# A change to a kernel

A Trainium2 kernel in raw Bass. Each change is traced through the code before it is run; then its result is given, and at the end why.

## The inputs

The reference program's inputs, by name, type and shape:

~~~text
L0_attn_x: float32 [4, 2048, 512]
L0_attn_w_qkv: float32 [1536, 512]
L0_attn_w_out: float32 [512, 512]
L0_attn_b_out: float32 [512]
L0_attn_random_features: float32 [64, 32]
L0_ffn_W_fc: float32 [2048, 512]
L0_ffn_ln_w: float32 [2048]
L0_ffn_ln_b: float32 [2048]
L0_ffn_W_proj: float32 [512, 2048]
~~~

## The kernel

This version passes the check below. Parts that the changes do not touch are left out, as marked.

~~~python
from contextlib import ExitStack
import numpy as np
import concourse.bass as bass
from concourse import mybir
F32 = mybir.dt.float32
F16 = mybir.dt.float16
BF16 = mybir.dt.bfloat16
I32 = mybir.dt.int32
ALU = mybir.AluOpType
ACT = mybir.ActivationFunctionType
AX = mybir.AxisListType
ABSMAX = bass.bass_isa.ReduceOp.max
P = 128
D = 512
KD = D // P
HEADS = 16
DH = D // HEADS
NF = 64
HID = 2048
NJ = HID // P
B, SEQ = 4, 2048
TOK = 512
SUB = TOK // P
TB = SEQ // TOK
PAIRS = HEADS // 2
SLOTS = 5
XS = 2 * KD * TOK
LN_EPS = 1e-5
VC = 65
GAMMA_EPS = 1e-6
DEN_EPS = 1e-6
X_UP = 2.0 ** 8
W_UP = 2.0 ** 8
# ... lines 34 to 36 left out
G_UP = 2.0 ** 5
# ... lines 38 to 41 left out
    for part in range(2):
# ... lines 43 to 48 left out
    pick = np.zeros((6, 2 * P), np.float32)
# ... lines 50 to 52 left out
def build_program(nc, x, w_qkv, w_out, b_out, rf, w_fc, ln_w, ln_b, w_proj, c_ident, c_sel, c_heads, c_pick, out):
# ... lines 54 to 56 left out
    with ExitStack() as ctx:
        def sb(name, shape, dt):
            return ctx.enter_context(nc.sbuf_tensor(name, shape, dt))
        def sem(name):
            return ctx.enter_context(nc.semaphore(name))
        xT = sb("xT", [P, SLOTS * XS], F16)
        wqkv = sb("wqkv", [P, 2, KD, 3 * D], F16)
        wo = sb("wo", [P, 2, KD, D], F16)
        wfc = sb("wfc", [P, KD, HID], BF16)
        wpj = sb("wpj", [P, NJ, D], BF16)
        S = sb("S", [P, TB * SUB * D], F32)
        A_bc = sb("A_bc", [P, D], F32)
        B_bc = sb("B_bc", [P, D], F32)
        bo_h = sb("bo_h", [P, D], F32)
        rfb = sb("rfb", [P, 2, 4 * NF], F16)
        nsel = sb("nsel", [P, PAIRS, P], BF16)
        heads16 = sb("heads16", [P, 2 * KD], F16)
        ident16 = sb("ident16", [P, P], F16)
        ident32 = sb("ident32", [P, P], F32)
        ones16 = sb("ones16", [P, 2], F16)
        wn = sb("wn", [P, NJ], F32)
        sc = sb("sc", [P, 16], F32)
        S_W, S_O, S_RF, S_E, S_NK, S_NS, S_CO, S_CR = range(8)
        col = lambda i: sc[:, i:i + 1]
        ARENA = 37376
        arena = sb("arena", [P, ARENA // 4], F32)
        def at(off, n, dt=F32):
            size = 4 if dt in (F32, I32) else 2
            v = arena[:, off // 4:(off + n * size) // 4]
            return v if dt == F32 else v.bitcast(dt)
        R = 0
# ... lines 88 to 96 left out
        KVQ = 16640
        qkT = at(KVQ, 2 * KD * TOK, F16).rearrange("p (a g n) -> p a g n", a=2, g=KD)
        sqL = at(KVQ + 8192, 2 * TOK).rearrange("p (a n) -> p a n", a=2)
        sqh = at(KVQ + 12288, KD * TOK, F16).rearrange("p (g n) -> p g n", g=KD)
        sql = at(KVQ + 16384, KD * TOK, F16).rearrange("p (g n) -> p g n", g=KD)
        gbuf = at(KVQ, 2 * TOK).rearrange("p (a n) -> p a n", a=2)
        accg = at(KVQ + 4096, TOK)
# ... lines 104 to 115 stand in the diff
            "p a (g n) -> p a g n", g=KD)
        yb = xat
        xhl = sb("xhl", [P, 2, 2, D], F16)
        kvs = sb("kvs", [P, PAIRS * P], F32)
        th = kvs[:, 0:D]
        kvb = sb("kvb", [P, PAIRS, P], F32)
        xres = kvb[:, :, :].rearrange("p a b -> p (a b)").rearrange("p (a n) -> p a n", a=2)
# ... lines 123 to 129 left out
        mhalf = sb("mhalf", [P, SUB], F32)
# ... lines 131 to 137 left out
        e2 = sb("e2", [P, SUB], F32)
        mm = sb("mm", [P, SUB], F32)
# ... lines 140 to 163 stand in the diff
        small = ps[2]
        proj = ps[3:5]
        feat = ps[5:7]
# ... lines 167 to 179 stand in the diff
        pe_t, t_ev = sem("pe_t"), sem("t_ev")
        p_full, p_free = sem("p_full"), sem("p_free")
        a_hi, a_sq, g_sqh, v_sql = sem("a_hi"), sem("a_sq"), sem("g_sqh"), sem("v_sql")
        pe_ssq, v_ssb, v_rt1, v_root, v_nk = sem("pe_ssq"), sem("v_ssb"), sem("v_rt1"), sem("v_root"), sem("v_nk")
        f_full, f_free, a_kp = sem("f_full"), sem("f_free"), sem("a_kp")
        pe_kv, v_kvz, v_kva = sem("pe_kv"), sem("v_kvz"), sem("v_kva")
        v_kvb0 = sem("v_kvb0")
        v_nh, v_nl, pe_nt, v_nt = sem("v_nh"), sem("v_nl"), sem("pe_nt"), sem("v_nt")
        pe_att, a_dn, v_num = sem("pe_att"), sem("a_dn"), sem("v_num")
        v_dt, v_rt, v_rr, g_mul, g_ah, v_al = (sem("v_dt"), sem("v_rt"), sem("v_rr"), sem("g_mul"), sem("g_ah"),
                                               sem("v_al"))
        pe_fc, a_g, g_free, a_gsq = sem("pe_fc"), sem("a_g"), sem("g_free"), sem("a_gsq")
        v_gh, v_gl, v_accs, g_accg = sem("v_gh"), sem("v_gl"), sem("v_accs"), sem("g_accg")
        pe_dn, a_yb, v_aph, v_apl, pe_st = sem("pe_dn"), sem("a_yb"), sem("v_aph"), sem("v_apl"), sem("pe_st")
        v_st, v_s3, v_s4, v_s5, g_rs, v_fr = (sem("v_st"), sem("v_s3"), sem("v_s4"), sem("v_s5"), sem("g_rs"),
                                              sem("v_fr"))
        v_y1, v_y, a_th, v_u, g_us, g_o = sem("v_y1"), sem("v_y"), sem("a_th"), sem("v_u"), sem("g_us"), sem("g_o")
        xr_in, o_out = sem("xr_in"), sem("o_out")
        sp_own, pe_own, a_own, g_own, v_own = sem("sp_own"), sem("pe_own"), sem("a_own"), sem("g_own"), sem("v_own")
        block = ctx.enter_context(nc.Block())
        def snap(engine, value):
            return value if isinstance(value, int) else engine.snap(value)
        def settle(engine, own):
            engine.sem_inc(own, 1)
        PU, FU = 64, 66
# ... lines 205 to 225 stand in the diff
                sp.dma_start(xln, x_v[ds(src, 1)].rearrange("a p s d -> p (a s) d")).then_inc(x_in, 16)
            def ffn_io(n):
                for s in range(SUB):
                    sp.wait_ge(g_o, 4 * n + s + 1)
                    settle(sp, sp_own)
                    sp.wait_ge(xr_in, 64 * n + 16 * s)
                    sp.dma_start(xres[:, s % 2, :], x_v[ds(n, 1), :, s, :].rearrange(
                        "a p d -> p (a d)")).then_inc(xr_in, 16)
                    if s:
                        sp.wait_ge(g_o, 4 * n + s + 2)
                        sp.dma_start(out_v[ds(n, 1), :, s - 1, :].rearrange("a p d -> p (a d)"),
                                     yb[:, s - 1, :]).then_inc(o_out, 16)
                sp.wait_ge(g_o, 4 * n + 4 + 2)
# ... lines 239 to 246 stand in the diff
                ffn_io(n0)
                if not last:
# ... lines 249 to 255 stand in the diff
            sp.wait_ge(o_out, 64 * B * TB)
        @block.tensor
# ... lines 258 to 273 stand in the diff
                for a in range(2):
                    for k in range(KD):
                        i = nc.tensor.transpose(t16[:, a * KD + k, :], xhl[:, s % 2, a, k * P:(k + 1) * P],
                                                ident16[:, :])
                i.then_inc(pe_t, 1)
# ... lines 279 to 282 left out
            def project_T(u, off, first, groups=range(KD), banks=None):
                for g in groups:
                    if banks is not None and g < 2:
                        pe.wait_ge(a_yb, banks + g + 1)
                    pe.wait_ge(p_free, u + g + 1)
                    o = proj[g % 2][:, :]
                    for i, (wa, xa) in enumerate(((0, 0), (0, 1), (1, 0))):
                        for k in range(KD):
                            c0 = first + g * P
                            ins = mm(o, wqkv[:, wa, k, c0:c0 + P], xmov(off, xa, k), i == 0 and k == 0,
                                     i == 2 and k == KD - 1)
                    ins.then_inc(p_full, 1)
            def project_v(u, off, s):
                pe.wait_ge(p_free, u + 4 + s + 1)
                o = proj[s % 2][:, :]
                for i, (wa, xa) in enumerate(((0, 0), (1, 0), (0, 1))):
                    for k in range(KD):
                        ins = mm(o, xT[:, ds(off + (xa * KD + k) * TOK + s * P, P)], wqkv[:, wa, k, 2 * D:3 * D],
                                 i == 0 and k == 0, i == 2 and k == KD - 1)
                ins.then_inc(p_full, 1)
            def square_sums(h4, r):
                pe.wait_ge(v_sql, h4 + 4 + 2)
                pe.wait_ge(v_ssb, r)
                for s in range(SUB):
                    for g in range(KD):
                        o = small[:, s * HEADS + g * 4:s * HEADS + g * 4 + 4]
                        mm(o, sqh[:, g, s * P:(s + 1) * P], heads16[:, 0:4], True, False)
                        ins = mm(o, sql[:, g, s * P:(s + 1) * P], heads16[:, 4:8], False, True)
# ... lines 311 to 399 left out
            def up(g0, off, j, i):
                pe.wait_ge(a_g, g0 + 1)
                for k in range(KD):
                    for a in range(2):
                        ins = mm(feat[i][:, :], wfc[:, k, ds(j * P, P)], xmov(off, a, k), k == 0 and a == 0,
                                 k == KD - 1 and a == 1)
                ins.then_inc(pe_fc, 1)
            def down_step(g0, n, j, i, first=False, last=False):
                pe.wait_ge(v_gl, g0 + 1 + 2)
                for s in range(SUB):
# ... lines 410 to 412 left out
                    ins = mm(down[s][:, :], gl[:, i, s * P:(s + 1) * P], wpj[:, ds(j, 1), :], False, last)
                ins.then_inc(pe_dn, 1)
            def ffn_sums(n):
                pe.wait_ge(v_apl, 2 * n + 2)
                pe.wait_ge(v_st, 2 * n)
                for s in range(SUB):
                    for q in range(2):
                        o = small[:, 2 * s + q:2 * s + q + 1]
                        mm(o, accp[:, 2 * q, s * P:(s + 1) * P], ones16[:, 0:1], True, False)
                        ins = mm(o, accp[:, 2 * q + 1, s * P:(s + 1) * P], ones16[:, 0:1], False, True)
                ins.then_inc(pe_st, 1)
            def ffn_tile(n, off, noff, first, last):
# ... lines 425 to 431 left out
                with pe.Fori(1, NJ // 2 - 1) as jj:
# ... lines 433 to 435 left out
                        down_step(g0 + j + i, n, j + i, i)
                for i in range(2):
# ... lines 438 to 448 stand in the diff
                    project_T(u, off, D, (1, 2, 3), banks=4 * n)
                    pe.wait_ge(a_yb, 4 * n + 4)
# ... lines 451 to 456 stand in the diff
                for s in (2, 3):
                    project_v(u, off, s)
                for s in range(SUB):
# ... lines 460 to 471 stand in the diff
                with pe.Fori(1, TB - 1) as t:
                    n = snap(pe, b * TB + t)
                    q_tile(b, t, n, snap(pe, b * PU + 28 + t * 8), snap(pe, b * FU + 34 + t * 8),
                           snap(pe, (n % SLOTS) * XS), snap(pe, ((n + 1) % SLOTS) * XS), False)
# ... lines 476 to 479 left out
                pe.wait_ge(f_free, FU * b + FU + 2)
# ... lines 481 to 485 left out
                pe.wait_ge(p_free, PU * b + PU + 2)
                pe.wait_ge(v_num, 32 * b + 32 + 2)
                pe.wait_ge(a_dn, 32 * b + 32 + 2)
                ffn_tile(n0, off0, snap(pe, ((n0 + 1) % SLOTS) * XS), True, False)
                with pe.Fori(1, TB - 1) as t:
                    n = snap(pe, b * TB + t)
                    ffn_tile(n, snap(pe, (n % SLOTS) * XS), snap(pe, ((n + 1) % SLOTS) * XS), False, False)
                ffn_tile_last = snap(pe, (n3 % SLOTS) * XS)
                ffn_tile(n3, ffn_tile_last, None, False, True)
                if last:
# ... lines 496 to 502 stand in the diff
        @block.scalar
# ... lines 504 to 526 stand in the diff
                act.wait_ge(p_full, u + g + 1)
                A(qkT[:, 0, g, :], proj[g % 2][:, :], ACT.Copy, scale=QK_DOWN).then_inc(a_hi, 1)
                act.wait_ge(v_sql, h4 + g + 1)
                A(sqL[:, g % 2, :], proj[g % 2][:, :], ACT.Square, scale=SQ_DOWN).then_inc(a_sq, 1)
            def exp_k(n, f, s, h):
                act.wait_ge(f_free, f + 2 * s + h + 3)
                v = kp[:, s % 2, h * D:(h + 1) * D]
                A(v, v, ACT.Exp, scale=col(S_E)).then_inc(a_kp, 1)
            def exp_q(n, f, p):
                act.wait_ge(f_full, f + p + 1)
                act.wait_ge(pe_att, 8 * n + p + 1)
                A(qp[:, p % 2, :], feat[p % 2][:, :], ACT.Exp, scale=col(S_E)).then_inc(f_free, 1)
            def denominators(n, p):
                act.wait_ge(pe_att, 8 * n + p + 1 + 2)
                if p % 2 == 0:
                    act.wait_ge(g_mul, 4 * n + p // 2 + 1)
# ... lines 543 to 557 left out
            def gelu_step(g0, i):
# ... lines 559 to 564 left out
                A(gsq[:, i, :], gbuf[:, i, :], ACT.Square).then_inc(a_gsq, 1)
            def tanh_step(e):
# ... lines 567 to 569 left out
                A(th, yb[:, ds(e % 4, 1), :].rearrange("p a d -> p (a d)"), ACT.Tanh, scale=0.5).then_inc(a_th, 1)
            def results(n, last):
                act.wait_ge(o_out, 64 * n)
                for s in ((2, 3, 0, 1) if last else range(SUB)):
                    act.wait_ge(pe_dn, 16 * n + 16 + 2)
                    A(yb[:, s, :], down[s][:, :], ACT.Copy).then_inc(a_yb, 1)
            def ffn_tile(n, prev, last):
                g0 = snap(act, 16 * n)
                with act.Fori(0, 2) as q:
                    for i in range(6):
                        gelu_step(g0 + 6 * q + 2 + i, i % 2)
                        if prev and i in (3, 5):
                            tanh_step(4 * n - 4 + 2 * q + i // 4)
# ... lines 583 to 589 stand in the diff
                    act.wait_ge(v_gl, 16 * n + 2)
                    act.wait_ge(g_accg, 16 * n + 2)
                    act.wait_ge(v_accs, 16 * n + 2)
                    act.wait_ge(a_gsq, 16 * n)
                for g in range(KD):
                    split_high(u, 32 * b + 4 * t, g, f)
                    if after_ffn and g:
                        tanh_step(4 * n - 4 + g - 1)
                    if not after_ffn and g == 2:
                        normalise(n + 1, 0)
                if after_ffn:
                    tanh_step(4 * n - 1)
# ... lines 602 to 613 stand in the diff
                with act.Fori(1, TB - 1) as t:
                    q_tile(b, t, snap(act, b * TB + t), snap(act, b * PU + 28 + t * 8), snap(act, b * FU + 34 + t * 8),
# ... lines 616 to 620 left out
                ffn_tile(n0, False, False)
                with act.Fori(1, TB - 1) as t:
                    ffn_tile(snap(act, b * TB + t), True, False)
                ffn_tile(n3, True, True)
                if last:
                    for q in range(SUB):
# ... lines 627 to 633 stand in the diff
        @block.gpsimd
# ... lines 635 to 646 stand in the diff
            def split_x(m, s):
                pool.wait_ge(pe_t, 4 * m + s + 1)
                pool.wait_ge(ln_xn, 4 * m + s + 1)
                settle(pool, g_own)
                g.tensor_scalar(xhl[:, s % 2, 0, :], xln[:, s, :], 1.0, 0.0, ALU.mult, ALU.add).then_inc(ln_hi, 1)
                pool.wait_ge(ln_hi, 4 * m + s + 1)
                g.tensor_tensor(xhl[:, s % 2, 1, :], xln[:, s, :], xhl[:, s % 2, 0, :],
                                ALU.subtract).then_inc(ln_lo, 1)
            def square_high(h4, r, gg):
# ... lines 656 to 658 left out
                g.tensor_scalar(sqh[:, gg, :], sqL[:, gg % 2, :], 1.0 / SQ_LIFT, 0.0, ALU.mult,
                                ALU.add).then_inc(g_sqh, 1)
            def attention_high(n, gg):
                pool.wait_ge(v_rr, 4 * n + gg + 1)
                pool.wait_ge(v_num, 8 * n + 2 * gg + 2 + 2)
# ... lines 664 to 695 left out
            def first_sum(n, g0):
                pool.wait_ge(a_g, g0 + 3)
                pool.wait_ge(v_apl, 2 * n)
                settle(pool, g_own)
                g.tensor_scalar(accg, gbuf[:, 0, :], 1.0, 0.0, ALU.mult, ALU.add).then_inc(g_accg, 1)
# ... lines 701 to 703 left out
            def ffn_tile(n, prev):
# ... lines 705 to 709 left out
                with pool.Fori(0, 2) as q:
                    for i in range(6):
                        sum_step(g0 + 6 * q + 2 + i, i % 2)
                        if prev and i in (3, 5):
                            finish(4 * n - 4 + 2 * q + i // 4)
                for i in range(2):
                    sum_step(g0 + NJ - 2 + i, i)
# ... lines 717 to 723 stand in the diff
                    ffn_root(n - 1)
                    pool.wait_ge(pe_st, n)
                    settle(pool, g_own)
                for gg in range(KD):
                    square_high(h4, r, gg)
                    if after_ffn and gg:
                        finish(4 * n - 4 + gg - 1)
                if after_ffn:
# ... lines 732 to 742 stand in the diff
                q_tile(b, TB - 1, n3, False, True)
                ffn_tile(n0, False)
                with pool.Fori(1, TB) as t:
                    ffn_tile(snap(pool, b * TB + t), True)
                if last:
                    ffn_root(n3)
                    for q in range(SUB):
# ... lines 750 to 756 stand in the diff
        @block.vector
        def _(dve):
            v = nc.vector
            steps = [0]
            def then(ins):
# ... lines 762 to 835 stand in the diff
                    v.bn_stats(bst[:, s, :], xln[:, s, :]).then_inc(ln_st, 1)
                for s in range(SUB):
# ... lines 838 to 841 left out
                v.tensor_scalar(ve[:, :], mv[:, :, 1], LN_EPS, None, ALU.add).then_inc(ln_ve, 1)
            def x_scales(m):
                dve.wait_ge(ln_rstd, m + 1)
                v.tensor_scalar(xsc[:, :], rstd[:, :], X_UP, None, ALU.mult).then_inc(ln_sc, 1)
                v.scalar_tensor_tensor(xnb[:, :], mv[:, :, 0], -X_UP, rstd[:, :], ALU.mult, ALU.mult).then_inc(ln_sc, 1)
            def xT_out(m, soff, s):
# ... lines 848 to 857 stand in the diff
                                       ALU.subtract).then_inc(p_free, 1)
            def square_low(h4, g):
                dve.wait_ge(g_sqh, h4 + g + 1)
                v.scalar_tensor_tensor(sql[:, g, :], sqh[:, g, :], -SQ_LIFT, sqL[:, g % 2, :], ALU.mult,
                                       ALU.add).then_inc(v_sql, 1)
            def sums_out(r):
                dve.wait_ge(pe_ssq, r + 1)
                v.tensor_scalar(ssb[:, :], small[:, 0:SUB * HEADS], 2.0 ** -100, None, ALU.max).then_inc(v_ssb, 1)
            def roots(r):
# ... lines 867 to 869 left out
                dve.wait_ge(v_ssb, r + 1)
# ... lines 871 to 898 left out
            def add_kv(n, first):
                dve.wait_ge(pe_kv, 4 * n + 4 + 4)
                dve.wait_ge(v_kva, 2 * n)
                for j in range(2):
                    w = kvs[0:VC, j * D:(j + 1) * D]
                    if first:
                        v.tensor_copy(w, kvbank[j][0:VC, :]).then_inc(v_kva, 1)
                    else:
                        v.tensor_tensor(w, kvbank[j][0:VC, :], w, ALU.add).then_inc(v_kva, 1)
# ... lines 908 to 1038 left out
            def ffn_tile(n, prev, stats=False):
# ... lines 1040 to 1060 left out
                                silu_rows(4 * n - 4 + r, r)
                if stats:
# ... lines 1063 to 1069 stand in the diff
                h4 = 32 * b + 4 * t
                soff = snap(dve, ((n + 1) % SLOTS) * XS)
                e = 4 * n - 4
                if after_ffn:
                    split_sums(n - 1)
# ... lines 1075 to 1081 stand in the diff
                else:
                    x_stats(n + 1)
                for g in range(KD):
                    if after_ffn and g > 1:
# ... lines 1086 to 1117 left out
                v.tensor_scalar(nk[:, :], rsb[:, :], col(S_NK), None, ALU.mult).then_inc(v_nk, 1)
                v_out(n, u, 3)
                dve.wait_ge(v_nk, n + 1)
                for s in range(SUB):
# ... lines 1122 to 1133 stand in the diff
                           False, False)
                t = TB - 1
                q_tile(b, t, n3, snap(dve, b * PU + 28 + t * 8), snap(dve, b * FU + 34 + t * 8), False, True)
                attention_low(n3, 3)
                for s in range(SUB):
                    out_rows(snap(dve, b * PU + 60), 3 * SUB * D, s)
# ... lines 1140 to 1143 left out
                if last:
# ... lines 1145 to 1148 left out
                    for q in range(SUB):
                        y_rows(16 * b + 12 + q, q, n3 + 1)
# ... lines 1151 to 1157 stand in the diff
def bcast(ap, n):
    return ap.unsqueeze(len(ap.shape)).broadcast_to([*ap.shape, n])
# ... lines 1160 to 1182 left out
~~~

## The check

Each version is built for the chip and then run in the instruction-level simulator with its race detector on. The run must end, and the outputs must be finite and agree with the reference within bounds. A version can fail by a data race, a semaphore race, a deadlock, NaN or inf, wrong values, a read of memory that it has not written, or a refusal by the build. The simulator fills memory that was never written with NaN and refuses most reads of bytes that still belong to an earlier tile.

## Change 1, to the kernel above

~~~diff
--- before.py
+++ after.py
@@ -104,12 +104,6 @@
         accs = at(KVQ + 6144, TOK)
         gsq = sqL
         accp = sqh
-        stage_qkv = at(0, KD * 3 * D).rearrange("p (k n) -> p k n", k=KD)
-        stage_wo = at(24576, KD * D).rearrange("p (k n) -> p k n", k=KD)
-        neg_pj = at(0, NJ * D, BF16).rearrange("p (j n) -> p j n", j=NJ)
-        stage_fc = S[:, :].rearrange("p (k n) -> p k n", k=KD)
-        stage_pj = xT[:, XS:].bitcast(F32).rearrange("p (j n) -> p j n", j=NJ)
-        neg_fc = wpj[:, :, :].rearrange("p j n -> p (j n)").rearrange("p (k n) -> p k n", k=KD)
         xln = S[:, 0:SUB * D].rearrange("p (s n) -> p s n", s=SUB)
         xat = sb("xat", [P, SUB, D], F32)
         attT = xat[:, :, :].bitcast(F16).rearrange("p (a b) n -> p a (b n)", a=2).rearrange(
@@ -140,24 +134,29 @@
         fv = sb("fv", [P, SUB], F32)
         frs = sb("frs", [P, SUB], F32)
         fr = sb("fr", [P, SUB], F32)
+        region = [S[:, (c + 1) * SUB * D:(c + 2) * SUB * D] for c in range(3)] + [
+            xat[:, :, :].rearrange("p s n -> p (s n)")]
         mx = sb("mx", [P, 4], F32)
+        mq = sb("mq", [P, 3], F32)
         gm = sb("gm", [P, 4], F32)
         pw = sb("pw", [P, 4], F32)
         ip = sb("ip", [P, 4], F32)
-        gpart = xhl[:, 1, 0, 0:4 * NJ].bitcast(F32).rearrange("p (a n) -> p a n", a=2)
         gsum = sb("gsum", [P, 2], F32)
         thr = sb("thr", [P, 2], F32)
         nthr = sb("nthr", [P, 2], F32)
-        ones32 = xhl[:, 0, 0, 0:2 * P].bitcast(F32)
-        lnwb = yb[:, 0, 0:2 * NJ].rearrange("p (a j) -> p a j", a=2)
-        lnr = yb[:, 0, 64:64 + 4 * NJ].rearrange("p (a j) -> p a j", a=4)
-        lnp = yb[:, 0, 128:128 + 4 * NJ].bitcast(BF16)[:, 0:6 * NJ].rearrange("p (j c) -> p j c", c=6)
-        rfT = yb[:, 0, 256:256 + NF]
-        heads32 = yb[:, 0, 384:392]
-        junk = yb[:, 1:3, :]
-        ab6 = yb[0:6, 3, :]
-        pick = xhl[0:6, 1, 1, :].bitcast(F32).rearrange("p (a n) -> p a n", a=2)
-        sel32 = kvb
+        ones32 = sb("ones32", [P, P], F32)
+        flat = kvb[:, :, :].rearrange("p a b -> p (a b)")
+        ab6 = flat[0:6, 0:D]
+        pick = flat[0:6, D:D + 2 * P].rearrange("p (a n) -> p a n", a=2)
+        lnwb = flat[:, 768:768 + 2 * NJ].rearrange("p (a j) -> p a j", a=2)
+        lnr = flat[:, 800:800 + 2 * NJ].rearrange("p (a j) -> p a j", a=2)
+        lnp = flat[:, 832:832 + 3 * NJ].bitcast(BF16).rearrange("p (j c) -> p j c", c=6)
+        heads32 = flat[:, 880:880 + 2 * KD]
+        gpart = flat[:, 896:896 + 2 * NJ].rearrange("p (a n) -> p a n", a=2)
+        sel32 = at(KVQ + 16384, PAIRS * P).rearrange("p (a b) -> p a b", a=PAIRS)
+        rfT = at(R, NF)
+        ternary = (wfc[:, :, :].rearrange("p k n -> p (k n)"), wpj[:, :, :].rearrange("p j n -> p (j n)"))
+        RG = SUB * D
         ps = [ctx.enter_context(nc.psum_tensor(f"bank{i}", [P, 512], F32)) for i in range(8)]
         kvbank = ps[0:2]
         attbank = ps[0:2]
@@ -167,13 +166,13 @@
         tbank = ps[7]
         down = [ps[0], ps[1], ps[3], ps[4]]
         t16 = tbank[:, :].bitcast(F16).rearrange("p (a n) -> p a n", n=P)
-        ld_qkv, ld_wo, ld_fc, ld_pj = sem("ld_qkv"), sem("ld_wo"), sem("ld_fc"), sem("ld_pj")
-        ld_small = sem("ld_small")
+        ld = [sem(f"ld_region{c}") for c in range(4)]
+        ld_small, ld_rest = sem("ld_small"), sem("ld_rest")
         v_set = sem("v_set")
         g_const = sem("g_const")
         v_max, g_max, v_scale = sem("v_max"), sem("g_max"), sem("v_scale")
         a_gpart, v_gsum, pe_gsum, v_thr = sem("a_gpart"), sem("v_gsum"), sem("pe_gsum"), sem("v_thr")
-        a_whi, v_neg = sem("a_whi"), sem("v_neg")
+        a_whi, v_wlo, g_neg, v_tern = sem("a_whi"), sem("v_wlo"), sem("g_neg"), sem("v_tern")
         pe_ab, v_ab, pe_abc, v_abc = sem("pe_ab"), sem("v_ab"), sem("pe_abc"), sem("v_abc")
         x_in, ln_st, ln_mv, ln_ve, ln_rstd = sem("x_in"), sem("ln_st"), sem("ln_mv"), sem("ln_ve"), sem("ln_rstd")
         ln_sc, ln_xn, ln_hi, ln_lo = sem("ln_sc"), sem("ln_xn"), sem("ln_hi"), sem("ln_lo")
@@ -205,21 +204,23 @@
         ROOT_STEPS = 11
         @block.sync
         def _(sp):
-            sp.dma_start(stage_qkv, w_qkv.rearrange("(k p) n -> p k n", p=P)).then_inc(ld_qkv, 16)
-            sp.dma_start(stage_wo, w_out.rearrange("(k p) n -> p k n", p=P)).then_inc(ld_wo, 16)
-            sp.dma_start(ident32[:, :], c_ident).then_inc(ld_small, 16)
-            sp.dma_start(heads32, c_heads).then_inc(ld_small, 16)
-            sp.dma_start(sel32[:, :, :], c_sel.rearrange("p (a b) -> p a b", a=PAIRS)).then_inc(ld_small, 16)
+            for dst, src in ((ident32[:, :], c_ident), (heads32, c_heads), (lnwb[:, 0, :], ln_w),
+                             (lnwb[:, 1, :], ln_b)):
+                sp.dma_start(dst, src).then_inc(ld_small, 16)
             for h in range(4):
                 sp.dma_start(rfT[h * DH:(h + 1) * DH, :], rf).then_inc(ld_small, 16)
-            sp.dma_start(lnwb[:, 0, :], ln_w).then_inc(ld_small, 16)
-            sp.dma_start(lnwb[:, 1, :], ln_b).then_inc(ld_small, 16)
-            sp.dma_start(bo_h[:, :], b_out.rearrange("(a d) -> a d", a=1).partition_broadcast(P)).then_inc(ld_small, 16)
-            sp.dma_start(pick, c_pick.rearrange("q (a p) -> q a p", a=2)).then_inc(ld_small, 16)
-            sp.dma_start(stage_fc, w_fc.rearrange("(k p) n -> p k n", p=P)).then_inc(ld_fc, 16)
-            sp.dma_start(stage_pj, w_proj.rearrange("(j p) n -> p j n", p=P)).then_inc(ld_pj, 16)
-            sp.wait_ge(v_neg, 2)
             sp.dma_start(xln, x_v[0]).then_inc(x_in, 16)
+            for c in (1, 2, 0):
+                sp.dma_start(region[c].rearrange("p (k n) -> p k n", k=KD), w_qkv[:, c * D:(c + 1) * D].rearrange(
+                    "(k p) n -> p k n", p=P)).then_inc(ld[c], 16)
+            sp.dma_start(region[3].rearrange("p (k n) -> p k n", k=KD),
+                         w_out.rearrange("(k p) n -> p k n", p=P)).then_inc(ld[3], 16)
+            sp.dma_start(sel32, c_sel.rearrange("p (a b) -> p a b", a=PAIRS)).then_inc(ld_rest, 16)
+            sp.dma_start(bo_h[:, :], b_out.rearrange("(a d) -> a d", a=1).partition_broadcast(P)).then_inc(ld_rest, 16)
+            sp.dma_start(pick, c_pick.rearrange("q (a p) -> q a p", a=2)).then_inc(ld_rest, 16)
+            for i, c in enumerate((1, 2, 0, 3)):
+                sp.wait_ge(v_wlo, i + 1)
+                sp.dma_start(region[c], w_fc[c * P:(c + 1) * P, :]).then_inc(ld[c], 16)
             def load_x(m):
                 src = snap(sp, m % (B * TB))
                 sp.wait_ge(ln_lo, 4 * m)
@@ -239,8 +240,6 @@
                 sp.dma_start(out_v[ds(n, 1), :, SUB - 1, :].rearrange("a p d -> p (a d)"),
                              yb[:, SUB - 1, :]).then_inc(o_out, 16)
             def row(b, last):
-                with sp.Fori(1, TB) as t:
-                    load_x(snap(sp, b * TB + t + 1))
                 sp.wait_ge(pe_att, 32 * b + 32 + 2)
                 settle(sp, sp_own)
                 n0 = snap(sp, b * TB)
@@ -249,7 +248,17 @@
                     load_x(snap(sp, n0 + TB + 1))
                 with sp.Fori(1, TB) as t:
                     ffn_io(snap(sp, b * TB + t))
-            load_x(1)
+                if not last:
+                    with sp.Fori(1, TB) as t:
+                        load_x(snap(sp, n0 + TB + t + 1))
+            for t in range(TB):
+                load_x(t + 1)
+                if t == 1:
+                    for c in range(4):
+                        sp.wait_ge(v_tern, c + 1)
+                        sp.dma_start(region[c].rearrange("p (j n) -> p j n", j=4), w_proj[4 * c * P:4 * (c + 1) * P, :]
+                                     .rearrange("(j p) n -> p j n", p=P)).then_inc(ld[c], 16)
+            sp.wait_ge(v_abc, 2)
             with sp.Fori(0, B - 1) as b:
                 row(b, False)
             row(B - 1, True)
@@ -258,16 +267,20 @@
         def _(pe):
             def mm(o, lhsT, rhs, start, stop, **kw):
                 return nc.tensor.matmul(o, lhsT, rhs, start=start, stop=stop, skip_group_check=True, **kw)
-            pe.wait_ge(g_const, 1)
-            pe.wait_ge(v_gsum, 2)
-            mm(small[:, 0:2], ones32, gsum[:, :], True, True).then_inc(pe_gsum, 1)
-            pe.wait_ge(v_neg, 4)
-            for j in range(NJ):
-                i = mm(feat[1][0:6, :], lnp[:, j, :], wpj[:, j, :], j == 0, j == NJ - 1)
-            i.then_inc(pe_ab, 1)
-            pe.wait_ge(v_ab, 1)
-            for h in range(2):
-                mm(proj[h][:, :], pick[:, h, :], ab6, True, True).then_inc(pe_abc, 1)
+            def weight_mean(q):
+                pe.wait_ge(g_const, 1)
+                pe.wait_ge(v_gsum, q + 1)
+                mm(small[:, 80 + q:81 + q], ones32[:, :], gsum[:, q:q + 1], True, True).then_inc(pe_gsum, 1)
+            def layer_norm_rows():
+                pe.wait_ge(v_tern, 8)
+                pe.wait_ge(v_ssb, TB)
+                for j in range(NJ):
+                    i = mm(small[0:6, :], lnp[:, j, :], wpj[:, j, :], j == 0, j == NJ - 1)
+                i.then_inc(pe_ab, 1)
+                for h in range(2):
+                    pe.wait_ge(v_ab if h == 0 else v_abc, 1)
+                    mm(small[:, :], pick[:, h, :], ab6, True, True).then_inc(pe_abc, 1)
+                pe.wait_ge(v_abc, 2)
             def transpose_x(m, s):
                 pe.wait_ge(ln_lo, 4 * m + s + 1)
                 pe.wait_ge(t_ev, 4 * m + s)
@@ -438,11 +451,13 @@
                     if not last:
                         up(g0 + NJ + i, noff, i, i)
                     down_step(g0 + NJ - 2 + i, n, NJ - 2 + i, i, last=i == 1)
-            def kv_tile(b, t, n, after_ffn=False):
+            def kv_tile(b, t, n, after_ffn=False, setup=None):
                 u = snap(pe, b * PU + t * 8)
                 f = snap(pe, b * FU + t * 8)
                 off = snap(pe, (n % SLOTS) * XS)
                 pe.wait_ge(t_ev, 4 * n + 4)
+                if setup == 0:
+                    pe.wait_ge(v_wlo, 1)
                 if after_ffn:
                     project_T(u, off, D, (0,), banks=4 * n)
                     ffn_sums(n - 1)
@@ -451,6 +466,8 @@
                     pe.wait_ge(v_st, 2 * n)
                 else:
                     project_T(u, off, D)
+                if setup == 0:
+                    pe.wait_ge(v_wlo, 2)
                 for s in range(2):
                     project_v(u, off, s)
                 square_sums(32 * b + 4 * t, 8 * b + t)
@@ -460,12 +477,12 @@
                     for h in range(2):
                         k_features(f, s, h)
                     transpose_x(n + 1, s)
+                    if setup in (0, 2) and s == SUB - 1:
+                        weight_mean(setup // 2)
                     if s:
                         kv_sums(n, u, s - 1)
                 kv_sums(n, u, SUB - 1)
             def row(b, last):
-                with pe.Fori(1, TB) as t:
-                    kv_tile(b, t, snap(pe, b * TB + t))
                 n0 = snap(pe, b * TB)
                 q_tile(b, 0, n0, snap(pe, b * PU + 32), snap(pe, b * FU + 34), snap(pe, (n0 % SLOTS) * XS),
                        snap(pe, ((n0 + 1) % SLOTS) * XS), True)
@@ -496,7 +513,11 @@
                     ffn_sums(n3)
                 else:
                     kv_tile(snap(pe, b + 1), 0, snap(pe, n0 + TB), after_ffn=True)
-            kv_tile(0, 0, 0)
+                    with pe.Fori(1, TB) as t:
+                        kv_tile(snap(pe, b + 1), t, snap(pe, n0 + TB + t))
+            for t in range(TB):
+                kv_tile(0, t, t, setup=t)
+            layer_norm_rows()
             with pe.Fori(0, B - 1) as b:
                 row(b, False)
             row(B - 1, True)
@@ -504,23 +525,22 @@
         def _(act):
             def A(o, i, f, **kw):
                 return nc.scalar.activation(o, i, f, **kw)
-            act.wait_ge(v_scale, 1)
-            A(wqkv[:, 0, :, :], stage_qkv, ACT.Copy, scale=col(S_W)).then_inc(a_whi, 1)
-            A(wo[:, 0, :, :], stage_wo, ACT.Copy, scale=col(S_O)).then_inc(a_whi, 1)
-            for q, (stage, l) in enumerate(((stage_fc, ld_fc), (stage_pj, ld_pj))):
-                act.wait_ge(l, 16)
-                flat = stage.rearrange("p a n -> p (a n)")
-                for c in range(NJ):
-                    if NJ * q + c >= 2:
-                        act.wait_ge(a_gpart, NJ * q + c - 1)
-                    A(junk[:, c % 2, :], flat[:, c * D:(c + 1) * D], ACT.Abs,
-                      accum_out=gpart[:, q, c:c + 1]).then_inc(a_gpart, 1)
             def normalise(m, s):
                 act.wait_ge(ln_sc, 2 * m + 2)
                 A(xln[:, s, :], xln[:, s, :], ACT.Identity, scale=xsc[:, s:s + 1],
                   bias=xnb[:, s:s + 1]).then_inc(ln_xn, 1)
+            def weight_sums(q, c):
+                act.wait_ge(ld[c], 16 * (2 + q))
+                for i in range(4):
+                    j = 4 * c + i
+                    A(ternary[q][:, j * D:(j + 1) * D], region[c][:, i * D:(i + 1) * D], ACT.Abs,
+                      accum_out=gpart[:, q, j:j + 1]).then_inc(a_gpart, 1)
             for s in range(SUB):
                 normalise(0, s)
+            act.wait_ge(v_scale, 1)
+            for c in (1, 2, 0, 3):
+                w, k = (wqkv[:, 0, :, c * D:(c + 1) * D], S_W) if c < 3 else (wo[:, 0, :, :], S_O)
+                A(w, region[c].rearrange("p (k n) -> p k n", k=KD), ACT.Copy, scale=col(k)).then_inc(a_whi, 1)
             def split_high(u, h4, g, fwait=None):
                 if fwait is not None and g == 0:
                     act.wait_ge(f_full, fwait)
@@ -583,7 +603,7 @@
                 for i in range(2 if last else 4):
                     gelu_step(g0 + NJ - 2 + i, i % 2)
                 results(n, last)
-            def kv_tile(b, t, n, after_ffn=False):
+            def kv_tile(b, t, n, after_ffn=False, setup=None):
                 u = snap(act, b * PU + t * 8)
                 f = snap(act, b * FU + t * 8)
                 if after_ffn:
@@ -602,12 +622,15 @@
                     normalise(n + 1, 0)
                 for s in range(1, SUB):
                     normalise(n + 1, s)
+                if setup in (0, 2):
+                    weight_sums(setup // 2, 0)
+                    weight_sums(setup // 2, 1)
                 for s in range(SUB):
                     for h in range(2):
                         exp_k(n, f, s, h)
+                    if setup in (0, 2) and s < 2:
+                        weight_sums(setup // 2, 2 + s)
             def row(b, last):
-                with act.Fori(1, TB) as t:
-                    kv_tile(b, t, snap(act, b * TB + t))
                 n0 = snap(act, b * TB)
                 n3 = snap(act, b * TB + TB - 1)
                 q_tile(b, 0, n0, snap(act, b * PU + 32), snap(act, b * FU + 34), True, False)
@@ -627,7 +650,10 @@
                         tanh_step(16 * b + 12 + q)
                 else:
                     kv_tile(snap(act, b + 1), 0, snap(act, n0 + TB), after_ffn=True)
-            kv_tile(0, 0, 0)
+                    with act.Fori(1, TB) as t:
+                        kv_tile(snap(act, b + 1), t, snap(act, n0 + TB + t))
+            for t in range(TB):
+                kv_tile(0, t, t, setup=t)
             with act.Fori(0, B - 1) as b:
                 row(b, False)
             row(B - 1, True)
@@ -635,12 +661,10 @@
         def _(pool):
             g = nc.gpsimd
             g.memset(mhalf[:, :], -0.5)
-            g.memset(ones32, 1.0)
+            g.memset(ones32[:, :], 1.0)
             g.memset(rfb[:, :, :], 0.0)
             g.memset(nrm[:, :, :], 0.0)
             g.memset(ones16[:, :], 1.0).then_inc(g_const, 1)
-            pool.wait_ge(v_max, 4)
-            g.partition_all_reduce(gm[:, :], mx[:, :], P, ABSMAX).then_inc(g_max, 1)
             def rsqrt_x(m):
                 pool.wait_ge(ln_ve, m + 1)
                 g.tensor_tensor(rstd[:, :], ve[:, :], mhalf[:, :], ALU.pow).then_inc(ln_rstd, 1)
@@ -717,7 +741,9 @@
             rsqrt_x(0)
             for s in range(SUB):
                 split_x(0, s)
-            def kv_tile(b, t, n, after_ffn=False):
+            pool.wait_ge(v_max, 6)
+            g.partition_all_reduce(gm[:, :], mx[:, :], P, ABSMAX).then_inc(g_max, 1)
+            def kv_tile(b, t, n, after_ffn=False, setup=None):
                 h4, r = 32 * b + 4 * t, 8 * b + t
                 rsqrt_x(n + 1)
                 if after_ffn:
@@ -732,11 +758,15 @@
                     finish(4 * n - 1)
                 for s in range(SUB):
                     split_x(n + 1, s)
+                if setup in (0, 2):
+                    q = setup // 2
+                    pool.wait_ge(v_thr, q + 1)
+                    for c in range(4):
+                        g.tensor_scalar(ternary[q][:, c * RG:(c + 1) * RG], region[c], nthr[:, q:q + 1], None,
+                                        ALU.is_lt).then_inc(g_neg, 1)
             def row(b, last):
                 n0 = snap(pool, b * TB)
                 n3 = snap(pool, b * TB + TB - 1)
-                with pool.Fori(1, TB) as t:
-                    kv_tile(b, t, snap(pool, b * TB + t))
                 q_tile(b, 0, n0, True, False)
                 with pool.Fori(1, TB - 1) as t:
                     q_tile(b, t, snap(pool, b * TB + t), False, False)
@@ -750,7 +780,11 @@
                         finish(16 * b + 12 + q)
                 else:
                     kv_tile(snap(pool, b + 1), 0, snap(pool, n0 + TB), after_ffn=True)
-            kv_tile(0, 0, 0)
+                    with pool.Fori(1, TB) as t:
+                        kv_tile(snap(pool, b + 1), t, snap(pool, n0 + TB + t))
+            for t in range(TB):
+                kv_tile(0, t, t, setup=t)
+            pool.wait_ge(v_tern, 8)
             with pool.Fori(0, B - 1) as b:
                 row(b, False)
             row(B - 1, True)
@@ -762,74 +796,22 @@
                 steps[0] += 1
                 ins.then_inc(v_set, 1)
                 dve.wait_ge(v_set, steps[0])
-            for s_, k_ in ((p_free, 2), (f_free, 2), (v_sql, 2), (pe_kv, 4), (pe_att, 2), (v_num, 2), (a_dn, 2),
-                           (g_mul, 2), (a_g, 2), (v_gl, 2), (g_accg, 2), (v_accs, 2), (a_yb, 4), (pe_t, 2),
-                           (pe_dn, 2), (g_o, 2)):
-                dve.sem_inc(s_, k_)
-            v.memset(mx[:, :], 0.0)
-            dve.wait_ge(ld_small, 16 * 11)
-            v.tensor_copy(ident16[:, :], ident32[:, :])
-            then(v.tensor_copy(heads16[:, :], heads32))
-            v.tensor_reduce(mx[:, 2:3], rfT, AX.X, ALU.max, apply_absolute_value=True).then_inc(v_max, 1)
-            v.tensor_reduce(mx[:, 3:4], lnwb[:, 0, :], AX.X, ALU.max, apply_absolute_value=True).then_inc(v_max, 1)
-            dve.wait_ge(ld_qkv, 16)
-            v.tensor_reduce(mx[:, 0:1], stage_qkv.rearrange("p k n -> p (k n)"), AX.X, ALU.max,
-                            apply_absolute_value=True).then_inc(v_max, 1)
-            dve.wait_ge(ld_wo, 16)
-            v.tensor_reduce(mx[:, 1:2], stage_wo.rearrange("p k n -> p (k n)"), AX.X, ALU.max,
-                            apply_absolute_value=True).then_inc(v_max, 1)
-            dve.wait_ge(g_max, 1)
-            then(v.tensor_scalar(pw[:, :].bitcast(I32), gm[:, :].bitcast(I32), 0x7F800000, None, ALU.bitwise_and))
-            then(v.tensor_scalar(pw[:, :], pw[:, :], 2.0 ** -100, None, ALU.max))
-            then(v.reciprocal(ip[:, :], pw[:, :]))
-            v.tensor_scalar(col(S_W), ip[:, 0:1], W_UP, None, ALU.mult)
-            v.tensor_scalar(col(S_O), ip[:, 1:2], W_UP, None, ALU.mult)
-            v.tensor_scalar(col(S_RF), ip[:, 2:3], W_UP, None, ALU.mult)
-            v.scalar_tensor_tensor(col(S_E), pw[:, 0:1], 2.0 ** -16, pw[:, 2:3], ALU.mult, ALU.mult)
-            v.tensor_scalar(col(S_NK), ip[:, 2:3], 2.0 ** 19, None, ALU.mult)
-            v.tensor_scalar(col(S_NS), ip[:, 2:3], -(2.0 ** 13), None, ALU.mult)
-            v.scalar_tensor_tensor(col(S_CO), pw[:, 0:1], 2.0 ** -14, pw[:, 1:2], ALU.mult, ALU.mult)
-            v.tensor_scalar(col(S_CR), pw[:, 3:4], 1.0 / G_UP, None, ALU.mult)
-            then(v.tensor_scalar(wn[:, :], lnwb[:, 0, :], ip[:, 3:4], G_UP, ALU.mult, ALU.mult))
-            v.tensor_scalar(nsel[:, :, :], sel32[:, :, :], col(S_NS), None, ALU.mult)
-            v.tensor_scalar(bo_h[:, :], bo_h[:, :], 0.5, None, ALU.mult).then_inc(v_scale, 1)
-            then(v.tensor_copy(lnr[:, 0, :], wn[:, :]))
-            then(v.tensor_copy(lnr[:, 1, :], lnwb[:, 1, :]))
-            for part in range(3):
-                for q in range(2):
-                    then(v.tensor_copy(lnp[:, :, 3 * q + part], lnr[:, q, :]))
-                    if part < 2:
-                        then(v.tensor_tensor(lnr[:, q, :], lnr[:, q, :], lnp[:, :, 3 * q + part], ALU.subtract))
-            for h in range(4):
-                r = slice(h * DH, (h + 1) * DH)
-                ins = v.tensor_scalar(rfb[r, 0, h * NF:(h + 1) * NF], rfT[r, :], sc[r, S_RF:S_RF + 1], None, ALU.mult)
-            then(ins)
-            for h in range(4):
-                r = slice(h * DH, (h + 1) * DH)
-                v.scalar_tensor_tensor(rfb[r, 1, h * NF:(h + 1) * NF], rfT[r, :], sc[r, S_RF:S_RF + 1],
-                                       rfb[r, 0, h * NF:(h + 1) * NF], ALU.mult, ALU.subtract)
-            for i, (w, stage, c) in enumerate(((wqkv, stage_qkv, S_W), (wo, stage_wo, S_O))):
-                dve.wait_ge(a_whi, i + 1)
-                then(v.scalar_tensor_tensor(w[:, 1, :, :].rearrange("p k n -> p (k n)"),
-                                            stage.rearrange("p k n -> p (k n)"), col(c),
-                                            w[:, 0, :, :].rearrange("p k n -> p (k n)"), ALU.mult, ALU.subtract))
-            for q in range(2):
-                dve.wait_ge(a_gpart, NJ * (q + 1))
-                v.tensor_reduce(gsum[:, q:q + 1], gpart[:, q, :], AX.X, ALU.add).then_inc(v_gsum, 1)
-            dve.wait_ge(pe_gsum, 1)
-            then(v.tensor_scalar(thr[:, :], small[:, 0:2], 1.0 / (HID * D), GAMMA_EPS, ALU.mult, ALU.add))
-            then(v.tensor_scalar(nthr[:, :], thr[:, :], -0.5, None, ALU.mult))
-            then(v.tensor_scalar(thr[:, :], thr[:, :], 0.5, None, ALU.mult))
-            for q, (stage, neg, w) in enumerate(((stage_fc, neg_fc, wfc), (stage_pj, neg_pj, wpj))):
-                v.tensor_scalar(neg, stage, nthr[:, q:q + 1], None, ALU.is_lt).then_inc(v_neg, 1)
-                dve.wait_ge(v_neg, 2 * q + 1)
-                v.scalar_tensor_tensor(w[:, :, :], stage, thr[:, q:q + 1], neg, ALU.is_gt,
-                                       ALU.subtract).then_inc(v_neg, 1)
-            dve.wait_ge(pe_ab, 1)
-            v.tensor_copy(ab6, feat[1][0:6, :]).then_inc(v_ab, 1)
-            for h, dst in enumerate((A_bc, B_bc)):
-                dve.wait_ge(pe_abc, h + 1)
-                v.tensor_copy(dst[:, :], proj[h][:, :]).then_inc(v_abc, 1)
+            def threshold(q):
+                dve.wait_ge(pe_gsum, q + 1)
+                t, nt = thr[:, q:q + 1], nthr[:, q:q + 1]
+                then(v.tensor_scalar(t, small[:, 80 + q:81 + q], 1.0 / (HID * D), GAMMA_EPS, ALU.mult, ALU.add))
+                then(v.tensor_scalar(t, t, 0.5, None, ALU.mult))
+                v.tensor_scalar(nt, t, -1.0, None, ALU.mult).then_inc(v_thr, 1)
+            def make_ternary(q, c):
+                dve.wait_ge(g_neg, 4 * q + c + 1)
+                w = ternary[q][:, c * RG:(c + 1) * RG]
+                v.scalar_tensor_tensor(w, region[c], thr[:, q:q + 1], w, ALU.is_gt, ALU.subtract).then_inc(v_tern, 1)
+            def layer_norm_rows():
+                dve.wait_ge(pe_ab, 1)
+                v.tensor_copy(ab6, small[0:6, :]).then_inc(v_ab, 1)
+                for h, dst in enumerate((A_bc, B_bc)):
+                    dve.wait_ge(pe_abc, h + 1)
+                    v.tensor_copy(dst[:, :], small[:, :]).then_inc(v_abc, 1)
             def x_stats(m):
                 dve.wait_ge(x_in, 16 * m + 16)
                 for s in range(SUB):
@@ -848,10 +830,67 @@
                 dve.wait_ge(pe_t, 4 * m + s + 1 + 2)
                 dst = xT[:, ds(soff, XS)].rearrange("p (a n) -> p a n", n=TOK)[:, :, s * P:(s + 1) * P]
                 v.tensor_scalar(dst, t16, 1.0, None, ALU.mult).then_inc(t_ev, 1)
+            for s_, k_ in ((p_free, 2), (f_free, 2), (v_sql, 2), (pe_kv, 4), (pe_att, 2), (v_num, 2), (a_dn, 2),
+                           (g_mul, 2), (a_g, 2), (v_gl, 2), (g_accg, 2), (v_accs, 2), (a_yb, 4), (pe_t, 2),
+                           (pe_dn, 2), (g_o, 2)):
+                dve.sem_inc(s_, k_)
+            dve.wait_ge(ld_small, 16 * 8)
+            v.tensor_copy(ident16[:, :], ident32[:, :])
+            then(v.tensor_copy(heads16[:, :], heads32))
             x_stats(0)
-            x_scales(0)
+            v.tensor_reduce(mx[:, 2:3], rfT, AX.X, ALU.max, apply_absolute_value=True).then_inc(v_max, 1)
+            v.tensor_reduce(mx[:, 3:4], lnwb[:, 0, :], AX.X, ALU.max, apply_absolute_value=True).then_inc(v_max, 1)
+            for i, c in enumerate((1, 2, 0, 3)):
+                dve.wait_ge(ld[c], 16)
+                dst = mq[:, i:i + 1] if c < 3 else mx[:, 1:2]
+                ins = v.tensor_reduce(dst, region[c], AX.X, ALU.max, apply_absolute_value=True)
+                if i == 0:
+                    ins.then_inc(v_max, 1)
+                    x_scales(0)
+                elif i < 3:
+                    then(ins)
+                else:
+                    ins.then_inc(v_max, 1)
+            dve.wait_ge(v_max, 4)
+            v.tensor_reduce(mx[:, 0:1], mq[:, :], AX.X, ALU.max).then_inc(v_max, 2)
             for s in range(SUB):
                 xT_out(0, 0, s)
+            dve.wait_ge(g_max, 1)
+            then(v.tensor_scalar(pw[:, :].bitcast(I32), gm[:, :].bitcast(I32), 0x7F800000, None, ALU.bitwise_and))
+            then(v.tensor_scalar(pw[:, :], pw[:, :], 2.0 ** -100, None, ALU.max))
+            then(v.reciprocal(ip[:, :], pw[:, :]))
+            v.tensor_scalar(col(S_W), ip[:, 0:1], W_UP, None, ALU.mult)
+            v.tensor_scalar(col(S_O), ip[:, 1:2], W_UP, None, ALU.mult)
+            v.tensor_scalar(col(S_RF), ip[:, 2:3], W_UP, None, ALU.mult)
+            v.scalar_tensor_tensor(col(S_E), pw[:, 0:1], 2.0 ** -16, pw[:, 2:3], ALU.mult, ALU.mult)
+            v.tensor_scalar(col(S_NK), ip[:, 2:3], 2.0 ** 19, None, ALU.mult)
+            v.tensor_scalar(col(S_NS), ip[:, 2:3], -(2.0 ** 13), None, ALU.mult)
+            v.scalar_tensor_tensor(col(S_CO), pw[:, 0:1], 2.0 ** -14, pw[:, 1:2], ALU.mult, ALU.mult)
+            v.tensor_scalar(col(S_CR), pw[:, 3:4], 1.0 / G_UP, None, ALU.mult)
+            then(v.tensor_scalar(wn[:, :], lnwb[:, 0, :], ip[:, 3:4], G_UP, ALU.mult, ALU.mult))
+            dve.wait_ge(ld_rest, 48)
+            v.tensor_scalar(nsel[:, :, :], sel32[:, :, :], col(S_NS), None, ALU.mult)
+            v.tensor_scalar(bo_h[:, :], bo_h[:, :], 0.5, None, ALU.mult).then_inc(v_scale, 1)
+            for h in range(4):
+                r = slice(h * DH, (h + 1) * DH)
+                ins = v.tensor_scalar(rfb[r, 0, h * NF:(h + 1) * NF], rfT[r, :], sc[r, S_RF:S_RF + 1], None, ALU.mult)
+            then(ins)
+            for h in range(4):
+                r = slice(h * DH, (h + 1) * DH)
+                v.scalar_tensor_tensor(rfb[r, 1, h * NF:(h + 1) * NF], rfT[r, :], sc[r, S_RF:S_RF + 1],
+                                       rfb[r, 0, h * NF:(h + 1) * NF], ALU.mult, ALU.subtract)
+            for i, c in enumerate((1, 2, 0, 3)):
+                dve.wait_ge(a_whi, i + 1)
+                w, k = (wqkv[:, :, :, c * D:(c + 1) * D], S_W) if c < 3 else (wo[:, :, :, :], S_O)
+                v.scalar_tensor_tensor(w[:, 1, :, :], region[c].rearrange("p (k n) -> p k n", k=KD), col(k),
+                                       w[:, 0, :, :], ALU.mult, ALU.subtract).then_inc(v_wlo, 1)
+            then(v.tensor_copy(lnr[:, 0, :], wn[:, :]))
+            then(v.tensor_copy(lnr[:, 1, :], lnwb[:, 1, :]))
+            for part in range(3):
+                for q in range(2):
+                    then(v.tensor_copy(lnp[:, :, 3 * q + part], lnr[:, q, :]))
+                    if part < 2:
+                        then(v.tensor_tensor(lnr[:, q, :], lnr[:, q, :], lnp[:, :, 3 * q + part], ALU.subtract))
             def split_low(u, h4, g):
                 dve.wait_ge(a_sq, h4 + g + 1)
                 v.scalar_tensor_tensor(qkT[:, 1, g, :], proj[g % 2][:, :], QK_DOWN, qkT[:, 0, g, :], ALU.mult,
@@ -1063,7 +1102,7 @@
                     x_stats(n + 2)
                 for i in range(2):
                     ffn_step(g0 + NJ - 2 + i, NJ - 2 + i, i)
-            def kv_tile(b, t, n, after_ffn=False):
+            def kv_tile(b, t, n, after_ffn=False, setup=None):
                 u = snap(dve, b * PU + t * 8)
                 f = snap(dve, b * FU + t * 8)
                 r = 8 * b + t
@@ -1075,7 +1114,7 @@
                     dve.wait_ge(v_apl, 2 * n)
                     dve.wait_ge(pe_dn, 16 * n + 2)
                     settle(dve, v_own)
-                if isinstance(t, int):
+                if isinstance(t, int) and t == 0:
                     v.memset(vv[:, :, :, 2 * DH], 1.0)
                 if after_ffn:
                     x_scales(n + 1)
@@ -1122,12 +1161,18 @@
                     for h in range(2):
                         k_minus_norm(n, f, s, h)
                     xT_out(n + 1, soff, s)
-                add_kv(n, isinstance(t, int))
+                    if setup in (0, 2) and s == 2:
+                        q = setup // 2
+                        dve.wait_ge(a_gpart, NJ * (q + 1))
+                        v.tensor_reduce(gsum[:, q:q + 1], gpart[:, q, :], AX.X, ALU.add).then_inc(v_gsum, 1)
+                    if setup in (1, 3):
+                        make_ternary(setup // 2, s)
+                if setup in (0, 2):
+                    threshold(setup // 2)
+                add_kv(n, isinstance(t, int) and t == 0)
             def row(b, last):
                 n0 = snap(dve, b * TB)
                 n3 = snap(dve, b * TB + TB - 1)
-                with dve.Fori(1, TB) as t:
-                    kv_tile(b, t, snap(dve, b * TB + t))
                 q_tile(b, 0, n0, snap(dve, b * PU + 32), snap(dve, b * FU + 34), True, False)
                 with dve.Fori(1, TB - 1) as t:
                     q_tile(b, t, snap(dve, b * TB + t), snap(dve, b * PU + 28 + t * 8), snap(dve, b * FU + 34 + t * 8),
@@ -1151,7 +1196,11 @@
                         silu_rows(16 * b + 12 + q, q)
                 else:
                     kv_tile(snap(dve, b + 1), 0, snap(dve, n0 + TB), after_ffn=True)
-            kv_tile(0, 0, 0)
+                    with dve.Fori(1, TB) as t:
+                        kv_tile(snap(dve, b + 1), t, snap(dve, n0 + TB + t))
+            for t in range(TB):
+                kv_tile(0, t, t, setup=t)
+            layer_norm_rows()
             with dve.Fori(0, B - 1) as b:
                 row(b, False)
             row(B - 1, True)
~~~

### Trace

1. Hunks in order.
- Views: the old stages over arena, `S`, `xT` and `wpj` go. New `region[0..2]` are `S` columns 2048..8191, `region[3]` is `xat`. `mq` and `ones32` are new tensors. `ab6`, `pick`, `lnwb`, `lnr`, `lnp`, `heads32`, `gpart` move into `kvb`; `sel32` and `rfT` into the arena.
- Semaphores: `ld[0..3]`, `ld_rest`, `v_wlo`, `g_neg`, `v_tern` replace the old ones.
- Sync: new load order, `load_x` unrolled for row 0, w_proj loads at `t == 1`, later rows' loads moved to the end of `row`.
- Tensor: `weight_mean` and `layer_norm_rows` on bank `small`.
- Scalar: `normalise(0, s)` first, then weight splits; `weight_sums` in tiles 0 and 2.
- GpSimd: `partition_all_reduce` moves behind `rsqrt_x(0)` and `split_x(0, s)`; `is_lt` passes in tiles 0 and 2; `v_tern` 8 wait.
- Vector: set-up reordered, `x_stats(0)` ahead of every wait on GpSimd; `threshold`, `make_ternary`; `t == 0` tests.

2. View sizes. `flat` has 1024 words: `ab6` 0..511, `pick` 512..767, `lnwb` 768..799, `lnr` 800..831, `lnp` 832..879 (96 bf16 = 16 x 6), `heads32` 880..887, `gpart` 896..927. None overlap. `sel32` takes bytes 33024..37119 of 37376. It shares bytes with `sql`, first written by Vector's `square_low`, behind Vector's own `nsel` read. `rfT` at arena byte 0 is read last by the `rfb` operations, ahead of tile 0 on Vector. Closed.

3. Counts. `ld_small`: 4 + 4 loads = 128, and the wait is 16*8. `ld_rest`: 3 loads = 48. `v_max`: `rfT` 1, `lnwb` 2, region 1 gives 3, region 3 gives 4, the last reduce adds 2 to reach 6. GpSimd waits 6, Vector waits 4 before reading `mq`. The removed `memset(mx)` leaves columns 2, 3, 1 and 0 each fully written. The Trainium skill states compute increments of 1; `then_inc(v_max, 2)` is a small risk, with nothing printed that refuses it.

4. Region reuse. Sync waits `v_wlo` i+1 and then loads w_fc into regions 1, 2, 0, 3. Vector's `v_wlo` follows `a_whi` i+1, so both readers are done. `weight_sums(0, c)` waits `ld[c]` 32. w_proj loads wait `v_tern` c+1, behind `g_neg` c+1. `weight_sums(1, c)` waits 48. w_fc region c is row block k=c of 2048 columns, matching `ternary[0]` slice c; w_proj region c is j = 4c..4c+3 of 512 columns. Values match. The Abs results go into `ternary[q]`; GpSimd overwrites them only after `v_thr`, reached through `a_gpart` 16, `v_gsum`, `pe_gsum`. Closed.

5. Can tile 0 deadlock? Before it, `split_x(0, 2)` needs `pe_t` 3, met by one transpose plus the preset 2. Later transposes need `t_ev`, from `xT_out(0, s)`, which Vector reaches before `dve.wait_ge(g_max, 1)`. In tile 0 Vector waits `a_gpart` 16 at s=2. Scalar's last sums come after `exp_k` for s=1, whose inputs Vector supplied at s=1. PE's `weight_mean(0)` at s=3 waits `v_gsum` 1, made at s=2. `threshold(0)` follows the loop. GpSimd waits `v_thr` 1 after all four `split_x(1, s)`. No cycle in the printed lines.

6. Tiles 1 to 3. Tile 1 makes `v_tern` 1..4. Sync has already issued `load_x(2)`, so tile 1's transposes have input; then it waits `v_tern`, loads w_proj and issues `load_x(3)`. Tile 2 repeats the sums with `ld` 48; tile 3 makes `v_tern` 5..8. Row loads: row 0 gets x 1..4, and later rows n0+TB+1..n0+TB+4, the same sequence as before, ending at 16, wrapped by the modulo. No deadlock.

7. Bank `small`. `weight_mean(0)` writes column 80 after `v_gsum`, which Vector issues after `sums_out` has read columns 0..63. Tile 1's `square_sums` waits `v_sql` of tile 1, behind `threshold(0)`. `layer_norm_rows` waits `v_tern` 8; each reuse waits `v_ab` or `v_abc`. The bank is never shared at one time.

8. Weights at first use. K projections wait `v_wlo` 1 (c=1), V projections `v_wlo` 2 (c=2). Q and output weights come behind `v_tern` 8. `ident16` reaches PE through `then`, `ln_ve`, `ln_rstd`, `ln_sc`, `ln_xn`, `ln_lo`. `ones32` and `ones16` are covered by `g_const`; `rfb`'s memset precedes Vector's writes through `g_max`. Closed.

9. A remaining memset is `g.memset(mhalf[:, :], -0.5)`, with no increment of its own; the last memset of the group raises `g_const`. The first reader is `rsqrt_x(0)`: `pool.wait_ge(ln_ve, m + 1)`, then `g.tensor_tensor(rstd[:, :], ve[:, :], mhalf[:, :], ALU.pow)`. Which wait proves the memset finished? In the old order, `x_stats(0)` stood behind `dve.wait_ge(g_max, 1)` and behind `pe_gsum`, whose matmul waited `g_const`. So `ln_ve` 1 implied that GpSimd's memsets were done.

10. In the new order Vector's path to `ln_ve` 1 is `ld_small` 128, the `ident16` and `heads16` copies with `v_set`, `x_in` 16, then the statistics. No GpSimd increment is on it. `g_const` is waited on only by PE in `weight_mean`, in tile 0. GpSimd takes no wait on `g_const`, and its `g_max` operation is now behind the read. Write and read of `mhalf` are therefore joined by issue order alone.

11. Does same-engine order count? Elsewhere on GpSimd, Vector and Scalar the printed code does not lean on it: `split_x` waits its own `ln_hi` before reading `xhl`, Vector uses `then`, and the old Scalar loop waited on its own `a_gpart` two steps back merely to reuse `junk`. The Trainium skill says consecutive Pool instructions are no barrier between the Q7 cores, and warns about partitions that a different core wrote. Here each core reads its own 16 partitions, so silicon is less exposed, yet no semaphore orders the pair. A detector that asks for completion order reports it; one that grants GpSimd its queue order does not.

12. Other same-engine pairs. `mq` is covered by `then` and `v_max` 4; `thr` by `then`; `lnr` and `lnp` by `then`; `ab6` by `v_ab`. `weight_sums` writes distinct slices. Only `mhalf` lost its cover.

13. Space. Named tensors come to about 207,300 bytes of about 212,800; further small ones are left out, so the total cannot be formed. Growth is about 0.5 KiB, a mild risk.

14. Weighing. Staging, thresholds, counts and bank use close. The one unclosed access is met first: the `mhalf` read in `rsqrt_x(0)`, unordered with its memset on every schedule, though harmless if GpSimd's own order is accepted. The code's habit of waiting on its own engine tips the forecast to a data race, with a pass close behind.

Verdict before the run: it fails with a data race (chance of passing: 44 in 100).

### Result

The version failed with a data race.

~~~text
RaceCondition: Single-core race (core 0)
READ(mhalf) without proper synchronization with prior op WRITE(mhalf) which is Pool instruction #5, but this READ is only synchronized with Pool instructions through #4.
Prior Instruction I-8318 :  PL Memset out=[dt.float32@mhalf_set:[[4, 128], [1, 4]]] mode=Const constant=3204448256 
Current Instruction I-8324 :  PL TensorTensor wait:S[ln_ve]>=1 out=[dt.float32@rstd_set:[[4, 128], [1, 4]]] in=[dt.float32@ve_set:[[4, 128], [1, 4]], dt.float32@mhalf_set:[[4, 128], [1, 4]]] op=AluOpType.pow  update:S[ln_rstd]++1
~~~

## Trying a fix

Step 10 already found this fault. The message's READ of `mhalf`, I-8324, waits only for `ln_ve` 1, whose path covers Pool through #4; the memset I-8318 is Pool #5. GpSimd must itself wait for `g_const` 1 before `rsqrt_x(0)`.

~~~diff
--- before.py
+++ after.py
@@ -666,4 +666,5 @@
             g.memset(nrm[:, :, :], 0.0)
             g.memset(ones16[:, :], 1.0).then_inc(g_const, 1)
+            pool.wait_ge(g_const, 1)
             def rsqrt_x(m):
                 pool.wait_ge(ln_ve, m + 1)
~~~

The last memset raises `g_const`, and the message counts Pool instructions in order, so a wait for 1 covers #5 and the other memsets before any read. Nothing else raises `g_const`, and the memsets wait for nobody, so no deadlock follows. The patch adds no bytes. The remaining risk is a second fault in the reordered set-up, behind this early stop, above all in left-out lines; the printed chains for regions, thresholds and bank `small` close. Chance of passing: 77 in 100.

The patched version passed the check.

The patched version passes, so on the checked run the new wait orders the first `mhalf` read and no second fault shows; it was not run on a chip. The patch cures the fault for the check and keeps the whole reordering. GpSimd gives up only issuing past its memsets before `g_const` rises. The try's "must itself wait" is too strict: a wait for `g_const` 1 on Vector, ahead of the increment of `ln_ve` that `rsqrt_x(0)` waits for, would order the read too, as the waits on Vector did before the change (not run).

## Why change 1 failed

The rule is that the checker takes a read on GpSimd as ordered after a write on GpSimd only where a wait or an explicit drain proves that the write completed; issue order is not such proof. It comes from the race message. Before the change the proof came through Vector: `x_stats(0)` stood behind `dve.wait_ge(g_max, 1)` and `dve.wait_ge(pe_gsum, 1)`, so `ln_ve` carried it.

For a chip, the Trainium skill's GPSIMD page places the stale-read hazard where a different core wrote the partitions. `mhalf` is written and read over the same 128 partitions from the same start, so each core reads its own share.

On a chip. Only the checker objects to this; by the code and the pages no harm to the result on a chip follows (not run).

The trace in hindsight. Steps 9 and 10 decided it. Step 10 places PE's wait on `g_const` in tile 0 only; `weight_mean(1)` waits on it in tile 2 as well, and nothing turns on that. Step 11's doubt whether the checker grants GpSimd its queue order is settled: it does not.

Step 13's "about 207,300 bytes" fits the printed large tensors only without `ones32` (207,252). With `ones32` they make 207,764, and the printed small ones bring it to 207,960, still under about 212,800.

The patched version keeps `then_inc(v_max, 2)` and passes, so step 3's doubt is settled for the check, as are the deadlock and space doubts. Step 2 on `rfT` and step 5 on the first transposes rested partly on left-out lines.

To carry over. When set-up work is reordered across engines, follow each constant from its memset to its first read and find the wait that proved completion; a semaphore such as `ln_ve` may have carried that proof only through waits that now come later, even when writer and reader share GpSimd.
